# Sharing out the last batch's closing scale and shift among the Vector, Scalar and GpSimd engines, with the store order to match

A Trainium2 kernel in raw Bass, reviewed for correctness before it was run.

## The reference

~~~python
import numpy as np
import jax
import jax.numpy as jnp
def _softmax(x, axis=-1):
    return jax.nn.softmax(x, axis=axis)
def _gelu(x):
    return jax.nn.gelu(x, approximate=True)
def _silu(x):
    return jax.nn.silu(x)
def _sigmoid(x):
    return jax.nn.sigmoid(x)
def _layernorm(x, axis=-1, eps=1e-05):
    m = jnp.mean(x, axis=axis, keepdims=True)
    v = jnp.var(x, axis=axis, keepdims=True)
    return (x - m) / jnp.sqrt(v + eps)
def _scatter_add(tgt, idx, src, axis=0):
    return tgt.at[idx].add(src)
def _segment_sum(src, seg, n):
    return jax.ops.segment_sum(src, seg, n)
kernel_name = 'mk_cond_seq_d1_seqx_r4_b5667f'
def setup_inputs(seed: int=0):
    np.random.seed(seed)
    _w = jnp.asarray
    def _rec_inputs():
        import jax
        import jax.numpy as jnp
        _rk = jax.random.key(seed)
        x = -1.528e-05 + 0.9999 * jax.random.normal(jax.random.fold_in(_rk, 1), (4, 512, 512), jnp.float32)
        _lenS = 512 - jax.random.randint(jax.random.fold_in(_rk, 7), (4,), 0, max(1, 512 // 4) + 1, jnp.int32)
        _lenS2 = 512 - jax.random.randint(jax.random.fold_in(_rk, 8), (4,), 0, max(1, 512 // 4) + 1, jnp.int32)
        itok_B_1_2 = jax.random.randint(jax.random.fold_in(_rk, 11), (4,), 1, 3, jnp.int32)
        return (x, itok_B_1_2)
    x, itok_B_1_2 = _rec_inputs()
    def _L0_cond_setup():
        import jax, jax.numpy as jnp
        import numpy as np
        B, S, H = (8, 512, 512)
        BN = 256
        E = 3
        LN_EPS = 1e-05
        key = jax.random.key(seed)
        ks = jax.random.split(key, 8)
        stream = jax.random.randint(ks[0], (B,), 0, E, dtype=jnp.int32)
        hidden_states = jax.random.normal(ks[1], (B, S, H), dtype=jnp.float32)
        W_down = jax.random.normal(ks[2], (E, H, BN), dtype=jnp.float32) * 0.02
        b_down = jnp.zeros((E, BN), dtype=jnp.float32)
        W_up = jax.random.normal(ks[3], (E, BN, H), dtype=jnp.float32) * 0.02
        b_up = jnp.zeros((E, H), dtype=jnp.float32)
        ln_w = jnp.ones((E, H), dtype=jnp.float32)
        ln_b = jnp.zeros((E, H), dtype=jnp.float32)
        return {'stream': stream, 'hidden_states': hidden_states, 'W_down': W_down, 'b_down': b_down, 'W_up': W_up, 'b_up': b_up, 'ln_w': ln_w, 'ln_b': ln_b}
    _L0_cond_all = _L0_cond_setup()
    _L0_cond_in = {k: v for k, v in _L0_cond_all.items() if k in ('W_down', 'b_down', 'W_up', 'b_up', 'ln_w', 'ln_b')}
    del _L0_cond_all
    return {'x': x, 'itok_B_1_2': itok_B_1_2, 'L0_cond_W_down': _L0_cond_in['W_down'], 'L0_cond_b_down': _L0_cond_in['b_down'], 'L0_cond_W_up': _L0_cond_in['W_up'], 'L0_cond_b_up': _L0_cond_in['b_up'], 'L0_cond_ln_w': _L0_cond_in['ln_w'], 'L0_cond_ln_b': _L0_cond_in['ln_b']}
def reference(x, itok_B_1_2, L0_cond_W_down, L0_cond_b_down, L0_cond_W_up, L0_cond_b_up, L0_cond_ln_w, L0_cond_ln_b):
    import jax
    import jax.numpy as jnp
    def _L0_cond_ref(stream, hidden_states, W_down, b_down, W_up, b_up, ln_w, ln_b):
        import jax, jax.numpy as jnp
        import numpy as np
        B, S, H = (8, 512, 512)
        BN = 256
        E = 3
        LN_EPS = 1e-05
        Wd = W_down[stream]
        bd = b_down[stream]
        Wu = W_up[stream]
        bu = b_up[stream]
        g = ln_w[stream]
        b = ln_b[stream]
        residual = hidden_states
        h = jnp.einsum('bsh,bhk->bsk', hidden_states, Wd) + bd[:, None, :]
        h = jax.nn.gelu(h, approximate=False)
        h = jnp.einsum('bsk,bkh->bsh', h, Wu) + bu[:, None, :]
        h = residual + h
        mean = jnp.mean(h, axis=-1, keepdims=True)
        var = jnp.mean(jnp.square(h - mean), axis=-1, keepdims=True)
        h = (h - mean) * jax.lax.rsqrt(var + LN_EPS)
        return h * g[:, None, :] + b[:, None, :]
    x = _L0_cond_ref(itok_B_1_2, x, L0_cond_W_down, L0_cond_b_down, L0_cond_W_up, L0_cond_b_up, L0_cond_ln_w, L0_cond_ln_b)
    return x
_drawn_inputs = setup_inputs
def setup_inputs(seed=0):
    import zlib
    import numpy as np
    out = dict(_drawn_inputs(seed))
    spreads = {'L0_cond_b_down': (0.0, 0.416),
     'L0_cond_b_up': (0.0, 0.1),
     'L0_cond_ln_w': (1.0, 0.2),
     'L0_cond_ln_b': (0.0, 0.1)}
    factors = {}
    for name, (base, spread) in spreads.items():
        noise = np.random.default_rng([zlib.crc32(name.encode()), seed]).standard_normal(out[name].shape)
        drawn = base * np.exp(spread * noise) if base else spread * noise
        out[name] = jnp.asarray(drawn.astype(out[name].dtype))
    for name, factor in factors.items():
        out[name] = (out[name] * factor).astype(out[name].dtype)
    return out
~~~

## The kernel before

This version passed the check below.

~~~python
from contextlib import ExitStack
import concourse.bass as bass
from concourse import mybir
F32 = mybir.dt.float32
F32R = mybir.dt.float32r
ACT = mybir.ActivationFunctionType
ALU = mybir.AluOpType
P = 128
WARM_UP_PRODUCTS = 12
EPS = 1e-5
DMA = 16
BIAS_PAD = 64
def conditional_adapter_kernel(
    nc: bass.Bass,
    x_cols: bass.AP,
    expert_of_batch: bass.AP,
    weights: bass.AP,
    ln_rows: bass.AP,
    out: bass.AP,
):
    B, _, KT, S = x_cols.shape
    H = KT * P
    BN = (weights.shape[2] - BIAS_PAD) // (2 * KT * P) * P
    JT = BN // P
    TT = S // P
    HALF = KT // 2
    BIAS0 = KT * BN
    WD_END = BIAS0 + 8
    WU0 = BIAS0 + BIAS_PAD
    WROW = WU0 + JT * H
    assert WROW == weights.shape[2] and JT + KT <= 8
    assert (B, KT, JT, TT) == (4, 4, 2, 4) and H <= 512 and S <= 512
    out_rows = out.rearrange("b (p t) h -> b p t h", t=TT)
    LAST = B - 1
    with ExitStack() as ctx:
        def sb(name, shape, dt=F32):
            return ctx.enter_context(nc.sbuf_tensor(name, shape, dt, align_bytes=64))
        def sem(name):
            return ctx.enter_context(nc.semaphore(name))
        x_raw = sb("x_raw", [P, B, KT, S])
        w_raw = sb("w_raw", [P, B, WROW])
        ln_gb = sb("ln_gb", [P, B, 2, H])
        x_res = sb("x_res", [P, 2, KT, S])
        x_hi = sb("x_hi", [P, 2, KT, S], F32R)
        x_lo = sb("x_lo", [P, 2, KT, S], F32R)
        wd_hi = sb("wd_hi", [P, 2, KT, BN], F32R)
        wd_lo = sb("wd_lo", [P, 2, KT, BN], F32R)
        wu_hi = sb("wu_hi", [P, 2, JT, H], F32R)
        wu_lo = sb("wu_lo", [P, 2, JT, H], F32R)
        hid_hi = sb("hid_hi", [P, 2, JT, S], F32R)
        hid_lo = sb("hid_lo", [P, 2, JT, S], F32R)
        result = sb("result", [P, 2, TT, H])
        stats = sb("stats", [P, 2, TT, 6])
        mean_var = sb("mean_var", [P, 2, TT, 2])
        var_eps = sb("var_eps", [P, 2, TT])
        rstd = sb("rstd", [P, 2, TT])
        minus_half = sb("minus_half", [P, TT])
        ident = sb("ident", [P, P])
        hid_ps = ctx.enter_context(nc.psum_tensor("hid_ps", [P, 2, JT, S], F32))
        y_ps = ctx.enter_context(nc.psum_tensor("y_ps", [P, TT, H], F32))
        def raw_wd(b, k0, k1):
            return w_raw[:, b, k0 * BN:k1 * BN].rearrange("q (k n) -> q k n", n=BN)
        def raw_wu(b, j0, j1):
            return w_raw[:, b, WU0 + j0 * H:WU0 + j1 * H].rearrange("q (j n) -> q j n", n=H)
        def bias_down(b, j):
            return w_raw[:, b, BIAS0 + j:BIAS0 + j + 1]
        def bias_up(b, k):
            return w_raw[:, b, BIAS0 + JT + k:BIAS0 + JT + k + 1]
        x_in = [[sem(f"x_in{b}{c}") for c in range(2)] for b in range(B)]
        first_wd_in = [sem(f"first_wd_in{c}") for c in range(2)]
        wd_in = [first_wd_in[1]] + [sem(f"wd_in{b}") for b in range(1, B)]
        wu_in = [sem(f"wu_in{b}") for b in range(B)]
        ln_in = [sem(f"ln_in{b}") for b in range(B)]
        stored = [[sem(f"stored{b}{c}") for c in range(2)] for b in range(LAST)]
        stored_last = [sem(f"stored_last{t}") for t in range(TT)]
        ident_zero = sem("ident_zero")
        ident_done = sem("ident_done")
        half_done = sem("half_done")
        first_wd_lo_done = sem("first_wd_lo_done")
        wd_lo_done = sem("wd_lo_done")
        wu_lo_done = sem("wu_lo_done")
        x_lo_done = sem("x_lo_done")
        rstd_done = sem("rstd_done")
        shifted = sem("shifted")
        first_wd_hi_done = sem("first_wd_hi_done")
        wd_hi_done = sem("wd_hi_done")
        wu_hi_done = sem("wu_hi_done")
        x_hi_done = sem("x_hi_done")
        x_res_done = sem("x_res_done")
        hid_hi_done = sem("hid_hi_done")
        hid_done = sem("hid_done")
        scaled = sem("scaled")
        early_x_hi_done = sem("early_x_hi_done")
        early_x_lo_done = sem("early_x_lo_done")
        hid_lo_done = sem("hid_lo_done")
        stats_done = sem("stats_done")
        mean_done = sem("mean_done")
        var_done = sem("var_done")
        centred = sem("centred")
        norm_done = sem("norm_done")
        last_norm_done = sem("last_norm_done")
        hid_ps_done = sem("hid_ps_done")
        res_placed = sem("res_placed")
        y_done = sem("y_done")
        EARLY = KT + HALF
        def psum_of_half(half):
            return LAST % 2 if half == 0 else 1 - LAST % 2
        def half_tokens(half):
            return slice(half * S // 2, (half + 1) * S // 2)
        SHARED_T = 1
        LAST_ON_DVE = [t for t in range(TT) if t != SHARED_T]
        block = ctx.enter_context(nc.Block())
        @block.sync
        def _(sp):
            expert = [sp.value_load(expert_of_batch[0:1, 0:1], min_val=0, max_val=weights.shape[0] - 1)]
            def row_of(b):
                return weights[bass.ds(expert[b], 1), :, :].rearrange("e q n -> (e q) n")
            def load_x(b, c):
                ks = slice(HALF * c, HALF * (c + 1))
                sp.dma_start(x_raw[:, b, ks, :], x_cols[b, :, ks, :]).then_inc(x_in[b][c], DMA)
            def load_wd(b):
                sp.dma_start(w_raw[:, b, 0:WD_END], row_of(b)[:, 0:WD_END]).then_inc(wd_in[b], DMA)
            def load_wu(b):
                sp.dma_start(w_raw[:, b, WU0:WROW], row_of(b)[:, WU0:WROW]).then_inc(wu_in[b], DMA)
            def load_ln(b):
                sp.dma_start(ln_gb[:, b, :, :].rearrange("q a h -> q (a h)"),
                             ln_rows[bass.ds(expert[b], 1), :].to_broadcast([P, 2 * H])).then_inc(ln_in[b], DMA)
            def store(b):
                for c in range(2):
                    ts = slice(2 * c, 2 * c + 2)
                    sp.wait_ge(norm_done, TT * b + 2 * c + 2)
                    sp.dma_start(out_rows[b, :, ts, :], result[:, b % 2, ts, :]).then_inc(stored[b][c], DMA)
            sp.dma_start(w_raw[:, 0, 0:HALF * BN], row_of(0)[:, 0:HALF * BN]).then_inc(first_wd_in[0], DMA)
            sp.dma_start(w_raw[:, 0, HALF * BN:WD_END], row_of(0)[:, HALF * BN:WD_END]).then_inc(first_wd_in[1], DMA)
            load_x(0, 1)
            load_wu(0)
            load_x(1, 0)
            load_x(1, 1)
            _, others = nc.values_load_multi_w_load_instructions(
                expert_of_batch[0:1, 1:B], engines=(mybir.EngineType.SP,), min_val=0, max_val=weights.shape[0] - 1)
            expert.extend(others)
            for b in range(1, B):
                if b > 1:
                    load_x(b, 0)
                    load_x(b, 1)
                load_wd(b)
                load_wu(b)
                load_ln(b - 1)
            load_ln(LAST)
            for b in range(LAST):
                store(b)
            for t in range(TT):
                if t == SHARED_T:
                    sp.wait_ge(shifted, 1)
                else:
                    sp.wait_ge(last_norm_done, LAST_ON_DVE.index(t) + 1)
                sp.dma_start(out_rows[LAST, :, t, :], result[:, LAST % 2, t, :]).then_inc(stored_last[t], DMA)
            for b in range(LAST):
                for c in range(2):
                    sp.wait_ge(stored[b][c], DMA)
            for t in range(TT):
                sp.wait_ge(stored_last[t], DMA)
        @block.gpsimd
        def _(pool):
            def lo_x(b, k):
                pool.wait_ge(x_hi_done, 2 * (b - 1) + k // HALF)
                nc.gpsimd.tensor_tensor(x_lo[:, b % 2, k, :], x_raw[:, b, k, :], x_hi[:, b % 2, k, :].bitcast(F32),
                                        ALU.subtract).then_inc(x_lo_done, 1)
            def lo_wd(b, c):
                pool.wait_ge(wd_hi_done, b)
                p, k0, k1 = b % 2, HALF * c, HALF * (c + 1)
                nc.gpsimd.tensor_tensor(wd_lo[:, p, k0:k1, :], raw_wd(b, k0, k1), wd_hi[:, p, k0:k1, :].bitcast(F32),
                                        ALU.subtract).then_inc(wd_lo_done, 1)
            def lo_wu(b, j):
                pool.wait_ge(wu_hi_done, b + 1)
                nc.gpsimd.tensor_tensor(wu_lo[:, b % 2, j, :], raw_wu(b, j, j + 1)[:, 0, :],
                                        wu_hi[:, b % 2, j, :].bitcast(F32), ALU.subtract).then_inc(wu_lo_done, 1)
            def inverse_std(b, t0, t1):
                pool.wait_ge(var_done, TT * b + t1)
                nc.gpsimd.tensor_tensor(rstd[:, b % 2, t0:t1], var_eps[:, b % 2, t0:t1], minus_half[:, t0:t1],
                                        ALU.pow).then_inc(rstd_done, t1 - t0)
            nc.gpsimd.memset(ident[:], 0.0).then_inc(ident_zero, 1)
            nc.gpsimd.memset(minus_half[:], -0.5).then_inc(half_done, 1)
            pool.wait_ge(ident_zero, 1)
            nc.gpsimd.affine_select(out=ident[:], in_=ident[:], compare_op=ALU.not_equal, fill=1.0, base=0,
                                    pattern=[[-1, P]], channel_multiplier=1).then_inc(ident_done, 1)
            pool.wait_ge(half_done, 1)
            pool.wait_ge(first_wd_hi_done, 1)
            nc.gpsimd.tensor_tensor(wd_lo[:, 0, :, P:BN], raw_wd(0, 0, KT)[:, :, P:BN],
                                    wd_hi[:, 0, :, P:BN].bitcast(F32), ALU.subtract).then_inc(first_wd_lo_done, 1)
            for b in range(B):
                for j in range(JT):
                    lo_wu(b, j)
                if b < LAST:
                    if b:
                        lo_x(b + 1, 0)
                        lo_x(b + 1, 1)
                    if b:
                        lo_wd(b + 1, 0)
                    lo_x(b + 1, 2)
                    lo_x(b + 1, 3)
                    if not b:
                        lo_wd(b + 1, 0)
                    lo_wd(b + 1, 1)
                    inverse_std(b, 0, 2)
                    inverse_std(b, 2, TT)
            for t in range(3):
                inverse_std(LAST, t, t + 1)
            pool.wait_ge(scaled, 1)
            nc.gpsimd.tensor_tensor(result[:, LAST % 2, SHARED_T, :], result[:, LAST % 2, SHARED_T, :],
                                    ln_gb[:, LAST, 1, :], ALU.add).then_inc(shifted, 1)
            inverse_std(LAST, 3, TT)
        @block.scalar
        def _(act):
            def hi_x(b, c):
                p, ks = b % 2, slice(HALF * c, HALF * (c + 1))
                act.wait_ge(x_in[b][c], DMA)
                if b >= 2 and c == 0:
                    act.wait_ge(hid_ps_done, JT * (b - 1))
                nc.scalar.activation(x_hi[:, p, ks, :], x_raw[:, b, ks, :], ACT.Copy).then_inc(x_hi_done, 1)
            def hi_wd(b):
                act.wait_ge(wd_in[b], DMA)
                nc.scalar.activation(wd_hi[:, b % 2, :, :], raw_wd(b, 0, KT), ACT.Copy).then_inc(wd_hi_done, 1)
            def hi_wu(b):
                act.wait_ge(wu_in[b], DMA)
                if b >= 2:
                    act.wait_ge(y_done, TT * (b - 1))
                nc.scalar.activation(wu_hi[:, b % 2, :, :], raw_wu(b, 0, JT), ACT.Copy).then_inc(wu_hi_done, 1)
            def residual(b):
                act.wait_ge(wd_in[b], DMA)
                if b >= 2:
                    act.wait_ge(res_placed, TT * (b - 1))
                for k in range(KT):
                    act.wait_ge(x_in[b][k // HALF], DMA)
                    nc.scalar.activation(x_res[:, b % 2, k, :], x_raw[:, b, k, :], ACT.Identity,
                                         bias=bias_up(b, k)).then_inc(x_res_done, 1)
            def gelu(b, j):
                p = b % 2
                act.wait_ge(hid_ps_done, JT * b + j + 1)
                nc.scalar.activation(hid_hi[:, p, j, :], hid_ps[:, p, j, :], ACT.Gelu,
                                     bias=bias_down(b, j)).then_inc(hid_hi_done, 1)
                nc.scalar.activation(hid_ps[:, p, j, :], hid_ps[:, p, j, :], ACT.Gelu,
                                     bias=bias_down(b, j)).then_inc(hid_done, 1)
            def gelu_half(half, j):
                p, q, tokens = LAST % 2, psum_of_half(half), half_tokens(half)
                act.wait_ge(hid_ps_done, JT * (LAST + half) + j + 1)
                nc.scalar.activation(hid_hi[:, p, j, tokens], hid_ps[:, q, j, 0:S // 2], ACT.Gelu,
                                     bias=bias_down(LAST, j)).then_inc(hid_hi_done, 1)
                nc.scalar.activation(hid_ps[:, q, j, 0:S // 2], hid_ps[:, q, j, 0:S // 2], ACT.Gelu,
                                     bias=bias_down(LAST, j)).then_inc(hid_done, 1)
            act.dma_start(x_raw[:, 0, 0:HALF, :], x_cols[0, :, 0:HALF, :]).then_inc(x_in[0][0], DMA)
            nc.scalar.preload_act_table(ACT.Gelu)
            for c in range(2):
                act.wait_ge(first_wd_in[c], DMA)
            nc.scalar.activation(wd_hi[:, 0, :, P:BN], raw_wd(0, 0, KT)[:, :, P:BN],
                                 ACT.Copy).then_inc(first_wd_hi_done, 1)
            residual(0)
            gelu(0, 0)
            hi_wu(0)
            gelu(0, 1)
            hi_x(1, 1)
            hi_wd(1)
            for b in range(1, B):
                hi_wu(b)
                residual(b)
                if b < LAST:
                    hi_x(b + 1, 0)
                    hi_wd(b + 1)
                    gelu(b, 0)
                    gelu(b, 1)
                    hi_x(b + 1, 1)
            for half in range(2):
                for j in range(JT):
                    gelu_half(half, j)
            act.wait_ge(rstd_done, TT * LAST + SHARED_T + 1)
            act.wait_ge(centred, TT * LAST + SHARED_T + 1)
            nc.scalar.activation(result[:, LAST % 2, SHARED_T, :], y_ps[:, SHARED_T, :], ACT.Copy,
                                 scale=rstd[:, LAST % 2, SHARED_T:SHARED_T + 1]).then_inc(scaled, 1)
        @block.vector
        def _(dve):
            def split_x(b, k):
                p, n = b % 2, KT * b + k + 1
                dve.wait_ge(x_in[b][k // HALF], DMA)
                nc.vector.tensor_copy(x_hi[:, p, k, :], x_raw[:, b, k, :]).then_inc(early_x_hi_done, 1)
                dve.wait_ge(early_x_hi_done, n)
                nc.vector.tensor_tensor(x_lo[:, p, k, :], x_raw[:, b, k, :], x_hi[:, p, k, :].bitcast(F32),
                                        ALU.subtract).then_inc(early_x_lo_done, 1)
            def lo_hidden(b, j):
                p = b % 2
                dve.wait_ge(hid_done, JT * b + j + 1)
                nc.vector.tensor_tensor(hid_lo[:, p, j, :], hid_ps[:, p, j, :], hid_hi[:, p, j, :].bitcast(F32),
                                        ALU.subtract).then_inc(hid_lo_done, 1)
            def lo_hidden_half(half, j):
                p, q, tokens = LAST % 2, psum_of_half(half), half_tokens(half)
                dve.wait_ge(hid_done, JT * (LAST + half) + j + 1)
                nc.vector.tensor_tensor(hid_lo[:, p, j, tokens], hid_ps[:, q, j, 0:S // 2],
                                        hid_hi[:, p, j, tokens].bitcast(F32), ALU.subtract).then_inc(hid_lo_done, 1)
            def tile_stats(b, t):
                dve.wait_ge(y_done, TT * b + t + 1)
                nc.vector.bn_stats(stats[:, b % 2, t, :], y_ps[:, t, :]).then_inc(stats_done, 1)
            def moments(b, t):
                dve.wait_ge(stats_done, TT * b + t + 1)
                nc.vector.bn_aggr(mean_var[:, b % 2, t, :], stats[:, b % 2, t, :]).then_inc(mean_done, 1)
            def shift_var(b, t0, t1):
                dve.wait_ge(mean_done, TT * b + t1)
                nc.vector.tensor_scalar(var_eps[:, b % 2, t0:t1], mean_var[:, b % 2, t0:t1, 1], EPS, None,
                                        ALU.add).then_inc(var_done, t1 - t0)
            def centre(b, t):
                p = b % 2
                dve.wait_ge(mean_done, TT * b + t + 1)
                if t == 0:
                    dve.wait_ge(ln_in[b], DMA)
                nc.vector.scalar_tensor_tensor(out=y_ps[:, t, :], in0=y_ps[:, t, :], scalar=mean_var[:, p, t, 0:1],
                                               in1=ln_gb[:, b, 0, :], op0=ALU.subtract,
                                               op1=ALU.mult).then_inc(centred, 1)
            def finish(b, t):
                p, n = b % 2, TT * b + t + 1
                dve.wait_ge(rstd_done, n)
                dve.wait_ge(centred, n)
                if b >= 2:
                    dve.wait_ge(stored[b - 2][t // 2], DMA)
                nc.vector.scalar_tensor_tensor(out=result[:, p, t, :], in0=y_ps[:, t, :], scalar=rstd[:, p, t:t + 1],
                                               in1=ln_gb[:, b, 1, :], op0=ALU.mult, op1=ALU.add).then_inc(
                                                   last_norm_done if b == LAST else norm_done, 1)
            for k in range(KT):
                split_x(0, k)
            split_x(1, 0)
            for j in range(JT):
                lo_hidden(0, j)
            split_x(1, 1)
            for b in range(LAST):
                for t in range(0, TT, 2):
                    tile_stats(b, t)
                    tile_stats(b, t + 1)
                    moments(b, t)
                    moments(b, t + 1)
                    shift_var(b, t, t + 2)
                    centre(b, t)
                    centre(b, t + 1)
                if b + 1 < LAST:
                    finish(b, 0)
                    finish(b, 1)
                    lo_hidden(b + 1, 0)
                    finish(b, 2)
                    finish(b, 3)
                    lo_hidden(b + 1, 1)
                else:
                    finish(b, 0)
                    lo_hidden_half(0, 0)
                    finish(b, 1)
                    lo_hidden_half(0, 1)
                    finish(b, 2)
                    lo_hidden_half(1, 0)
                    finish(b, 3)
            for t in range(TT):
                tile_stats(LAST, t)
                moments(LAST, t)
                shift_var(LAST, t, t + 1)
                centre(LAST, t)
                if t in LAST_ON_DVE:
                    finish(LAST, t)
                if t == 0:
                    lo_hidden_half(1, 1)
        @block.tensor
        def _(pe):
            def warm_up():
                pe.wait_ge(ident_done, 1)
                for _ in range(WARM_UP_PRODUCTS):
                    nc.tensor.matmul(y_ps[:, 0, 0:P], ident[:], ident[:], start=True, stop=True)
            def down_whole(j):
                for k in range(KT):
                    if k % HALF == 0:
                        pe.wait_ge(x_in[0][k // HALF], DMA)
                        pe.wait_ge(first_wd_in[k // HALF], DMA)
                    last = nc.tensor.matmul(hid_ps[:, 0, j, :], raw_wd(0, k, k + 1)[:, 0, j * P:(j + 1) * P],
                                            x_raw[:, 0, k, :], start=(k == 0), stop=(k == KT - 1))
                last.then_inc(hid_ps_done, 1)
            def x_hi_ready(b, k):
                if KT * b + k < EARLY:
                    pe.wait_ge(early_x_hi_done, KT * b + k + 1)
                else:
                    pe.wait_ge(x_hi_done, 2 * (b - 1) + k // HALF)
            def x_lo_ready(b, k):
                if KT * b + k < EARLY:
                    pe.wait_ge(early_x_lo_done, KT * b + k + 1)
                else:
                    pe.wait_ge(x_lo_done, KT * (b - 1) + k + 1 - HALF)
            def wd_hi_ready(b):
                if b == 0:
                    pe.wait_ge(first_wd_hi_done, 1)
                else:
                    pe.wait_ge(wd_hi_done, b)
            def wd_lo_ready(b, k):
                if b == 0:
                    pe.wait_ge(first_wd_lo_done, 1)
                else:
                    pe.wait_ge(wd_lo_done, 2 * (b - 1) + k // HALF + 1)
            def down(b, j, first):
                p = b % 2
                cols = slice(j * P, (j + 1) * P)
                for k in range(KT):
                    if first:
                        wd_hi_ready(b)
                        x_hi_ready(b, k)
                    nc.tensor.matmul(hid_ps[:, p, j, :], wd_hi[:, p, k, cols], x_hi[:, p, k, :],
                                     start=(k == 0), stop=False)
                    if first:
                        x_lo_ready(b, k)
                    nc.tensor.matmul(hid_ps[:, p, j, :], wd_hi[:, p, k, cols], x_lo[:, p, k, :],
                                     start=False, stop=False)
                    if first:
                        wd_lo_ready(b, k)
                    last = nc.tensor.matmul(hid_ps[:, p, j, :], wd_lo[:, p, k, cols], x_hi[:, p, k, :],
                                            start=False, stop=(k == KT - 1))
                last.then_inc(hid_ps_done, 1)
            def down_half(half, j):
                b, p, q = LAST, LAST % 2, psum_of_half(half)
                cols = slice(j * P, (j + 1) * P)
                tokens = half_tokens(half)
                for k in range(KT):
                    if (half, j) == (0, 0):
                        wd_hi_ready(b)
                        x_hi_ready(b, k)
                    nc.tensor.matmul(hid_ps[:, q, j, 0:S // 2], wd_hi[:, p, k, cols], x_hi[:, p, k, tokens],
                                     start=(k == 0), stop=False)
                    if (half, j) == (0, 0):
                        x_lo_ready(b, k)
                    nc.tensor.matmul(hid_ps[:, q, j, 0:S // 2], wd_hi[:, p, k, cols], x_lo[:, p, k, tokens],
                                     start=False, stop=False)
                    if (half, j) == (0, 0):
                        wd_lo_ready(b, k)
                    last = nc.tensor.matmul(hid_ps[:, q, j, 0:S // 2], wd_lo[:, p, k, cols], x_hi[:, p, k, tokens],
                                            start=False, stop=(k == KT - 1))
                last.then_inc(hid_ps_done, 1)
            def place_residual(b, t):
                pe.wait_ge(x_res_done, KT * (b + 1))
                if b:
                    pe.wait_ge(norm_done, TT * (b - 1) + t + 1)
                for k in range(KT):
                    last = nc.tensor.matmul(y_ps[:, t, k * P:(k + 1) * P], x_res[:, b % 2, k, t * P:(t + 1) * P],
                                            ident[:], start=(k == 0), stop=False, is_transpose=True,
                                            skip_group_check=True)
                last.then_inc(res_placed, 1)
            def up(b, t, j):
                p = b % 2
                rows = slice(t * P, (t + 1) * P)
                n = JT * b + j + 1
                if b == LAST and t >= 2:
                    n += JT
                if t == 0 or (t == 2 and b == LAST):
                    pe.wait_ge(hid_hi_done, n)
                    pe.wait_ge(wu_hi_done, b + 1)
                    pe.wait_ge(wu_lo_done, JT * b + j + 1)
                nc.tensor.matmul(y_ps[:, t, :], hid_hi[:, p, j, rows], wu_hi[:, p, j, :],
                                 start=False, stop=False, skip_group_check=True)
                nc.tensor.matmul(y_ps[:, t, :], hid_hi[:, p, j, rows], wu_lo[:, p, j, :],
                                 start=False, stop=False, skip_group_check=True)
                if t == 0 or (t == 2 and b == LAST):
                    pe.wait_ge(hid_lo_done, n)
                last = nc.tensor.matmul(y_ps[:, t, :], hid_lo[:, p, j, rows], wu_hi[:, p, j, :],
                                        start=False, stop=(j == JT - 1), skip_group_check=True)
                if j == JT - 1:
                    last.then_inc(y_done, 1)
            warm_up()
            for b in range(LAST):
                if b == 0:
                    down_whole(0)
                else:
                    down(b, 0, True)
                down(b, 1, b == 0)
                for t in range(TT if b == 0 else 2):
                    place_residual(b, t)
                for t, j in [(0, 0), (1, 0), (0, 1), (1, 1)]:
                    up(b, t, j)
                for t in range(2, TT):
                    if b:
                        place_residual(b, t)
                    for j in range(JT):
                        up(b, t, j)
            down_half(0, 0)
            down_half(0, 1)
            down_half(1, 0)
            place_residual(LAST, 0)
            place_residual(LAST, 1)
            up(LAST, 0, 0)
            up(LAST, 0, 1)
            down_half(1, 1)
            up(LAST, 1, 0)
            up(LAST, 1, 1)
            for t in range(2, TT):
                place_residual(LAST, t)
                for j in range(JT):
                    up(LAST, t, j)
def kernel(x, itok_B_1_2, L0_cond_W_down, L0_cond_b_down, L0_cond_W_up, L0_cond_b_up, L0_cond_ln_w, L0_cond_ln_b):
    import numpy as np
    import concourse.bacc as bacc
    from concourse.bass_utils import run_bass_kernel_spmd
    x = np.asarray(x)
    B, S, H = x.shape
    E, _, BN = L0_cond_W_down.shape
    kt, jt, tt = H // P, BN // P, S // P
    by_partition = lambda a, n: np.asarray(a).reshape(E, n, P, -1).transpose(0, 2, 1, 3).reshape(E, P, -1)
    biases = np.concatenate([by_partition(L0_cond_b_down, jt), by_partition(L0_cond_b_up, kt)], axis=2)
    arrays = {
        "x_cols": np.ascontiguousarray(x.reshape(B, P, tt, kt, P).transpose(0, 4, 3, 2, 1).reshape(B, P, kt, S)),
        "expert_of_batch": np.ascontiguousarray(np.asarray(itok_B_1_2).reshape(1, B)),
        "weights": np.concatenate([by_partition(L0_cond_W_down, kt),
                                   np.pad(biases, ((0, 0), (0, 0), (0, BIAS_PAD - jt - kt))),
                                   by_partition(L0_cond_W_up, jt)], axis=2),
        "ln_rows": np.concatenate([np.asarray(L0_cond_ln_w), np.asarray(L0_cond_ln_b)], axis=1),
    }
    nc = bacc.Bacc("TRN2", target_bir_lowering=False, num_devices=1)
    ins = [nc.dram_tensor(name, a.shape, mybir.dt.from_np(a.dtype), kind="ExternalInput").ap()
           for name, a in arrays.items()]
    out = nc.dram_tensor("out", (B, S, H), F32, kind="ExternalOutput").ap()
    conditional_adapter_kernel(nc, *ins, out)
    r = run_bass_kernel_spmd(nc, [arrays], core_ids=[0])
    return r.results[0]["out"]
~~~

## The change

In the last batch, the final normalisation of token tiles 1 and 2 is taken off the Vector engine, where previously only tile 1 was. The Scalar engine multiplies the centred PSUM tile by its reciprocal standard deviation, and GpSimd adds the layer-norm shift in place. The Vector engine keeps tiles 0 and 3, so the chain of tile 3 is no longer queued behind the finish of tile 2. The stores are issued in the expected completion order 0, 1, 3, 2, and the Scalar engine now waits directly for the old contents of each `result` slot to be stored.

~~~diff
--- before.py
+++ after.py
@@ -106,10 +106,10 @@
         def psum_of_half(half):
             return LAST % 2 if half == 0 else 1 - LAST % 2
         def half_tokens(half):
             return slice(half * S // 2, (half + 1) * S // 2)
-        SHARED_T = 1
-        LAST_ON_DVE = [t for t in range(TT) if t != SHARED_T]
+        SHARED = [1, 2]
+        LAST_ON_DVE = [t for t in range(TT) if t not in SHARED]
         block = ctx.enter_context(nc.Block())
         @block.sync
         def _(sp):
             expert = [sp.value_load(expert_of_batch[0:1, 0:1], min_val=0, max_val=weights.shape[0] - 1)]
@@ -148,11 +148,11 @@
                 load_ln(b - 1)
             load_ln(LAST)
             for b in range(LAST):
                 store(b)
-            for t in range(TT):
-                if t == SHARED_T:
-                    sp.wait_ge(shifted, 1)
+            for t in [0, 1, 3, 2]:
+                if t in SHARED:
+                    sp.wait_ge(shifted, SHARED.index(t) + 1)
                 else:
                     sp.wait_ge(last_norm_done, LAST_ON_DVE.index(t) + 1)
                 sp.dma_start(out_rows[LAST, :, t, :], result[:, LAST % 2, t, :]).then_inc(stored_last[t], DMA)
             for b in range(LAST):
@@ -203,14 +203,18 @@
                         lo_wd(b + 1, 0)
                     lo_wd(b + 1, 1)
                     inverse_std(b, 0, 2)
                     inverse_std(b, 2, TT)
-            for t in range(3):
-                inverse_std(LAST, t, t + 1)
-            pool.wait_ge(scaled, 1)
-            nc.gpsimd.tensor_tensor(result[:, LAST % 2, SHARED_T, :], result[:, LAST % 2, SHARED_T, :],
-                                    ln_gb[:, LAST, 1, :], ALU.add).then_inc(shifted, 1)
+            def shift(t):
+                pool.wait_ge(scaled, SHARED.index(t) + 1)
+                nc.gpsimd.tensor_tensor(result[:, LAST % 2, t, :], result[:, LAST % 2, t, :],
+                                        ln_gb[:, LAST, 1, :], ALU.add).then_inc(shifted, 1)
+            inverse_std(LAST, 0, 1)
+            inverse_std(LAST, 1, 2)
+            shift(1)
+            inverse_std(LAST, 2, 3)
             inverse_std(LAST, 3, TT)
+            shift(2)
         @block.scalar
         def _(act):
             def hi_x(b, c):
                 p, ks = b % 2, slice(HALF * c, HALF * (c + 1))
@@ -271,12 +275,14 @@
                     hi_x(b + 1, 1)
             for half in range(2):
                 for j in range(JT):
                     gelu_half(half, j)
-            act.wait_ge(rstd_done, TT * LAST + SHARED_T + 1)
-            act.wait_ge(centred, TT * LAST + SHARED_T + 1)
-            nc.scalar.activation(result[:, LAST % 2, SHARED_T, :], y_ps[:, SHARED_T, :], ACT.Copy,
-                                 scale=rstd[:, LAST % 2, SHARED_T:SHARED_T + 1]).then_inc(scaled, 1)
+            for t in SHARED:
+                act.wait_ge(rstd_done, TT * LAST + t + 1)
+                act.wait_ge(centred, TT * LAST + t + 1)
+                act.wait_ge(stored[LAST - 2][t // 2], DMA)
+                nc.scalar.activation(result[:, LAST % 2, t, :], y_ps[:, t, :], ACT.Copy,
+                                     scale=rstd[:, LAST % 2, t:t + 1]).then_inc(scaled, 1)
         @block.vector
         def _(dve):
             def split_x(b, k):
                 p, n = b % 2, KT * b + k + 1
~~~

## The check

The check is the build for the chip, then a run in the instruction-level simulator with its race detector on. The run must end, and the outputs must be finite and agree with the reference within bounds. The ways it can end:

A. it passes
B. a data race: two accesses to the same memory (SBUF, PSUM or DRAM) that nothing orders, a PSUM bank conflict among them
C. a semaphore race: a wait that different increments can meet, or an increment or clear that is not ordered with a wait and can change what the wait sees
D. deadlock or hang: instructions wait on each other for ever, whether the build finds the cycle, the simulator stops, or the run times out
E. NaN or inf turns up in an output or on the way
F. wrong values: finite, but they differ from the reference by more than the check allows
G. a read of memory that was never written or still holds another tile's data, or an access out of bounds
H. the build refuses the kernel: no space, an operand or instruction that the hardware rules do not allow, or a check of the builder such as low-precision accumulation
I. the chip stops the program with an error

## The review, before the run

With `LAST = 3`, `SHARED = [1, 2]` gives `LAST_ON_DVE = [0, 3]`. No use of `SHARED_T` remains. Inputs, matmuls and the first three batches are unchanged, so the risk lies in the tail.

**Reuse of `result[:, 1, t, :]`.** Batch 1 wrote these slots in `finish(1, t)`, and `store(1)` reads them by DMA. Previously tile 1 was protected only indirectly: `finish(LAST, 0)` waited for `stored[1][0]` before the Vector engine could raise `centred` to 14. That would not cover tile 2, because its half is `stored[1][1]` and the only Vector wait on it now is in `finish(LAST, 3)`, which comes later. The new `act.wait_ge(stored[LAST - 2][t // 2], DMA)` resolves to `stored[1][0]` for t=1 and `stored[1][1]` for t=2, so both are covered. The same chain (`norm_done`, DMA, `stored`) also orders the Scalar write after the old Vector write.

**`scaled` and `shifted`.** Scalar increments `scaled` twice, in order t=1, t=2. `shift(1)` waits for 1 and `shift(2)` for 2. GpSimd increments `shifted` twice, and SP waits for 1 at t=1 and 2 at t=2. Each semaphore has a single incrementing engine, so no other increment can satisfy a wait.

**`last_norm_done`.** It is incremented by `finish(LAST, 0)` and `finish(LAST, 3)`, giving 2. SP waits for 1 at t=0 and 2 at t=3. The old third increment is gone, and no wait asks for 3.

**`rstd_done` and `centred`.** Three batches leave both at 12. Scalar waits for 14 on each before tile 1 and 15 on each before tile 2. GpSimd reaches 13, 14, 15, 16 in column order, and the Vector engine raises `centred` in tile order. `finish(LAST, 3)` needs 16 on both.

**Deadlock.** This is the place deserving the least trust, because `shift(1)` now sits before `inverse_std(LAST, 2, 3)`.
- `shift(1)` needs Scalar tile 1, which needs `rstd_done` 14 (already issued by GpSimd) and `centre(LAST, 1)`.
- `centre(LAST, 1)` follows `finish(LAST, 0)`, which needs only `rstd_done` 13, and `lo_hidden_half(1, 1)`, which needs the GELUs that precede the Scalar tail.
- Tile 2's variance and centring do not wait for `shift(1)`.
- `inverse_std(LAST, 3, TT)` comes before `shift(2)`, so `finish(LAST, 3)` does not wait on the second shift.
- SP issues `store(1)` without needing anything from the Scalar tail, so the new `stored` waits are met. No cycle exists.

**PSUM.** `y_ps[:, t, :]` holds 512 fp32 values, exactly one 2 KiB bank. The Trainium skill's PSUM page says that two engines on one bank and quadrant collide, reads included. Scalar reads bank t=2 only after `centred` 15, hence after the PE writes, `bn_stats` and `centre`. Work still running on tile 3 is in another bank. GpSimd touches only SBUF.

**Small buffers.** Scalar may read `rstd` column 2 while GpSimd writes column 3. The bytes are disjoint, and the earlier version had the same overlap with columns 1 and 2. `var_eps` columns follow the same pattern.

**`ln_gb[:, LAST, 1, :]` on GpSimd.** It has no direct wait on `ln_in[3]`. The Vector engine waits for it in `centre(LAST, 0)`, then raises `centred`, which Scalar waits on before raising `scaled`, which GpSimd waits on. The order is transitive and held for tile 1 before.

**Stores.** `[0, 1, 3, 2]` visits each tile once. Each has its own `stored_last[t]`, and all four are awaited at the end.

**Numerics and operands.** Tile 2 computes `(y - mean) * g * rstd + b` in fp32, using the Copy with a `[P, 1]` scale and the in-place GpSimd add that tile 1 already used. Shapes match, and no buffer or semaphore is added.

Chances: A 95%, B 1.5%, C 0.8%, D 1%, E 0.2%, F 0.5%, G 0.3%, H 0.5%, I 0.2%.

Forecast: A.

## The result

The version passed the check. It also gave the right result on a Trainium2 chip.

## An earlier try

An earlier version of this change failed with a data race:

~~~text
RaceCondition: Single-core race (core 0)
WRITE(result) without proper synchronization with prior op READ(result) that updates stored11 to 16, but this WRITE only waited on stored11 >= 0. The prior op is SDMA packets on HWDGE queue of SP (qSPDynamicHW) engines 0,1,2,3,4,5,6,7,8,9,10,11,12,13,14,15 (#23 on engine 0).
Prior Instruction I-174 :  SP DMACopy wait:S[norm_done]>=8 out=[dt.float32@out_set+263168:[[2048, 128], [1, 1024]]] in=[dt.float32@result_set+3072:[[4096, 128], [1, 1024]]] queue=qSPDynamicHW mode=Copy oob_is_err=True cce_op=AluOpType.bypass single_packet=False ant_dge_precooked=True  update:S[stored11]+=16
Current Instruction I-388 : ACT Activation wait:S[centred]>=15 out=[dt.float32@result_set+3072:[[4096, 128], [1, 512]]] in=[dt.float32@y_ps_set+1024:[[2048, 128], [1, 512]], 0, dt.float32@rstd_set+6:[[8, 128], [1, 1]], 0] func=ActivationFunctionType.Copy  update:S[scaled]++1
~~~

From that version to this one:

~~~diff
--- before.py
+++ after.py
@@ -279,6 +279,7 @@
             for t in SHARED:
                 act.wait_ge(rstd_done, TT * LAST + t + 1)
                 act.wait_ge(centred, TT * LAST + t + 1)
+                act.wait_ge(stored[LAST - 2][t // 2], DMA)
                 nc.scalar.activation(result[:, LAST % 2, t, :], y_ps[:, t, :], ACT.Copy,
                                      scale=rstd[:, LAST % 2, t:t + 1]).then_inc(scaled, 1)
         @block.vector
~~~

## Why

**Reuse of `result[:, 1, t, :]`.** This is the place the evidence decides. With `LAST % 2 = 1`, the last batch overwrites the slots that `store(1)` reads by DMA. The message of the earlier try fits tile 2. `result_set+3072` is 2048 + 2·512, and `S[centred]>=15` is 12 + 2 + 1. The prior read waits for `norm_done` 8, starts at the same element and updates `stored11`, so it is the second half of batch 1's store.

Before the change, tile 2 was written by `finish(LAST, 2)`, which carries `dve.wait_ge(stored[b - 2][t // 2], DMA)`. Moving the write to the Scalar engine left that wait behind. Tile 2 then had only `rstd_done` 15 and `centred` 15.

Neither carries `stored[1][1]`. By `centre(LAST, 2)` the Vector engine has waited for `stored[1][0]` in `finish(LAST, 0)`, while its only wait on `stored[1][1]` is in `finish(LAST, 3)`, later in code order. `norm_done` reaching 8 lets the DMA start and says nothing of its end. The detector states this as `only waited on stored11 >= 0`.

The cure is `act.wait_ge(stored[LAST - 2][t // 2], DMA)`. For t=2 it is `stored[1][1]` at 16. It is the only line that differs between the failing and the passing version.

For t=1 the same line names `stored[1][0]`. That order already follows from `finish(LAST, 0)` standing ahead of `centre(LAST, 1)` on the Vector engine, and the version before passed without a Scalar wait. A version with the wait on tile 2 alone is not run.

**Handover from Scalar to GpSimd to SP.** `scaled` and `shifted` each have one incrementing engine and reach 2. `pool.wait_ge(scaled, SHARED.index(t) + 1)` asks for 1, then 2, in the order of the Scalar loop. SP asks for `shifted` 1 and 2 in the same way. A wait for 1 in both calls of `shift` would let the second add start without the Scalar write of tile 2 (not run).

**Order on GpSimd.** In code order it runs `inverse_std` for tiles 0 and 1, `shift(1)`, `inverse_std` for tiles 2 and 3, then `shift(2)`. When `shift(1)` waits for `scaled` 1, the Scalar engine needs `rstd_done` 14, which `inverse_std(LAST, 1, 2)` ahead of it has given. It also needs `centred` 14, for which the Vector engine needs nothing from `shift(1)`.

If `shift(1)` stood ahead of `inverse_std(LAST, 1, 2)`, GpSimd would wait on the Scalar engine. The Scalar engine would wait for `rstd_done` 14, which stands behind that wait: a deadlock (not run).

**Counts on the Vector side.** `LAST_ON_DVE` is now `[0, 3]`, so `last_norm_done` reaches 2. The store loop asks for 1 at t=0 and 2 at t=3. A leftover wait for 3 would never be met (not run).

**PSUM.** Each `y_ps[:, t, :]` fills one 2 KiB bank. The Scalar read of tile 2 follows `centred` 15, so the matmuls, `bn_stats` and `centre` on that bank are over. Later work of the Vector engine and the PE is on tile 3, in another bank.

**Values.** Tile 2, as `centre` leaves it in `y_ps`, is multiplied by `rstd` on the Scalar engine, and `ln_gb[:, LAST, 1, :]` is added on GpSimd. These are the two steps `finish` fuses, and the path tile 1 already took. `ln_gb` reaches GpSimd through `ln_in`, `centred` and `scaled`.

**Not settled.** Only the `stored` wait was tested by its absence. The other orders rest on reading the code and on one clean simulator run. No run shows whether the change saves time.

## On a chip

The chip run gave the right result, but a right value on a chip does not prove an order: whether the try without the `stored` wait would have gone wrong there is not run. The Trainium skill's page "DMA: Bandwidth & Descriptors" supports the repair, since only the full count of 16 means that a transfer is complete. Speed is left open, and nothing shown bears on it.

## The review in hindsight

The review was right, and the deciding step was on reuse of `result`: "That would not cover tile 2, because its half is `stored[1][1]` and the only Vector wait on it now is in `finish(LAST, 3)`, which comes later." That is the gap the earlier try was stopped for, and the review closed it by quoting the new wait and resolving it to `stored[1][1]`.

Two points remain. It named the deadlock question as the place deserving the least trust, though its own largest chance of failure, 1.5%, was on a data race, which is how the earlier try failed. In that section it also wrote that `finish(LAST, 0)` "needs only `rstd_done` 13", while `finish` waits for `centred` 13 and `stored[1][0]` as well. Both are met, so the conclusion stands, but the list was not complete.

## What to carry to other kernels

When an operation moves from one engine to another, list every wait that stood before it on the old engine and find each again on the new one, directly or through a semaphore it waits for. A neighbouring tile that is safe without a wait may owe that to an earlier wait on another engine, and that wait may cover only its own half of the buffer. Before overwriting a buffer that a DMA reads, look for the wait on that DMA's completion semaphore; the semaphore that let the DMA start does not serve.
